# A change to a kernel

A Trainium2 kernel in raw Bass. Each change is traced through the code before it is run; then its result is given, and at the end why.

## The inputs

The reference program's inputs, by name, type and shape:

~~~text
x: float32 [8, 128, 256]
fside_S2_0: float32 [128]
ctx_2048: float32 [8, 128, 256]
L0_attn_W_q: float32 [256, 256]
L0_attn_W_kv: float32 [256, 256]
L0_attn_W_o: float32 [256, 256]
L0_xattn_k: float32 [16, 256]
L0_ffn_W1: float32 [8, 256, 512]
L0_ffn_b1: float32 [8, 512]
L0_ffn_W2: float32 [8, 512, 512]
L0_ffn_b2: float32 [8, 512]
L0_ffn_W3: float32 [8, 512, 256]
L0_ffn_b3: float32 [8, 256]
L0_ffn_Wg: float32 [256, 8]
L0_ffn_bg: float32 [8]
L1_attn_Wqa: float32 [256, 192]
L1_attn_Wqb: float32 [192, 2048]
L1_attn_Wkva: float32 [256, 128]
L1_attn_Wkvb: float32 [64, 3072]
L1_attn_Wo: float32 [2048, 256]
L1_xattn_wq: float32 [256, 256]
L1_xattn_bq: float32 [256]
L1_xattn_wkv: float32 [512, 256]
L1_xattn_bkv: float32 [512]
L1_xattn_wp: float32 [256, 256]
L1_xattn_bp: float32 [256]
L1_ffn_w_gate: float32 [1024, 256]
L1_ffn_w_up: float32 [1024, 256]
L1_ffn_w_down: float32 [256, 1024]
~~~

## The kernel

This version passes the check below. Parts that the changes do not touch are left out, as marked.

~~~python
from contextlib import ExitStack
import numpy as np
import concourse.bass as bass
from concourse import mybir
P = 128
NT = 8
D = 256
DC = D // P
NE = 8
FH = 512
FC = FH // P
CH = 8
# ... lines 13 to 16 left out
H4 = 16
QL = 192
S4 = float(np.float32(P) ** np.float32(-0.5))
SLOTS = 2 * P
PAIRS = NT
SINGLES = NE - 1
ET = PAIRS + SINGLES
ROWS = PAIRS * SLOTS + SINGLES * P
TILE = [j // 2 + PAIRS * (j % 2) for j in range(ET)]
# ... lines 26 to 33 left out
F16 = mybir.dt.float16
# ... lines 35 to 38 left out
def shape_constants():
# ... lines 40 to 47 left out
    for h in range(16):
        for k in range(8):
            s = slice(16 * h, 16 * h + 16)
# ... lines 51 to 69 left out
    parts["before"] = np.tile(np.tril(np.ones((NE, NE))).reshape(1, -1), (P, 1))
# ... lines 71 to 75 left out
    return np.concatenate(list(parts.values()), 1).astype(np.float32), at
CONST_AT = shape_constants()[1]
def decoder_kernel(nc, a, out):
    with ExitStack() as ctx:
        named = {}
        def sem(name):
            if name not in named:
                named[name] = ctx.enter_context(nc.semaphore(name))
            return named[name]
        def sb(name, shape, dt=F32, scope=ctx):
            return scope.enter_context(nc.sbuf_tensor(name, shape, dt))
        bank = [ctx.enter_context(nc.psum_tensor(f"bank{k}", [P, 512], F32)) for k in range(8)]
        ncol = max(hi for _, hi in CONST_AT.values())
        nlate = min(CONST_AT[name][0] for name in EARLY)
        const = sb("const", [P, nlate])
        cst = {name: const[:, lo:hi] for name, (lo, hi) in CONST_AT.items() if name not in EARLY}
        x = sb("x", [P, NT, D])
# ... lines 93 to 105 stand in the diff
        st = sb("st", [P, NT, 6])
        mv = sb("mv", [P, NT, 2])
# ... lines 108 to 121 left out
        sb3 = ExitStack()
        b3 = sb("b3", [NE, D], F32, sb3)
        sb3.close()
        bv5 = sb("bv5", [P, D], F32)
        swg = ExitStack()
        wg = sb("wg", [P, DC, NE], F32, swg)
        swg.close()
# ... lines 129 to 154 left out
        sx = ExitStack()
        xn = sb("xn", [P, NT, D], F32, sx)
        xnT = sb("xnT", [P, DC, NT, P], F32, sx)
        sx.close()
        sx = ExitStack()
        sb("xn_place", [P, NT, D], F32, sx)
        combT = sb("combT", [NE, NT, P], F32, sx)
        sx.close()
        sx = ExitStack()
        xg = sb("xg", [P, 2, 2, D], F32, sx)
        xgT = sb("xgT", [P, 2, 2, DC, SLOTS], F16, sx)
        yb = sb("yb", [P, 2, 2, D], F32, sx)
        hf = sb("hf", [P, 2, 2 * SLOTS], F32, sx)
        sx.close()
        sb("row_place", [P, 2, NT, D])
        s3 = ExitStack()
        WE = 2 * 2 * FH + FC * D + 2 * FH
        wraw = sb("wraw", [P, 2, WE // 2], F32, s3)
        s3e = ExitStack()
        early = sb("early", [P, NE // 2, 2, WE], F16, s3e)
        const12 = sb("const12", [P, ncol - nlate], F32, s3e)
        cst.update({name: const12[:, lo - nlate:hi - nlate] for name, (lo, hi) in CONST_AT.items() if name in EARLY})
        s1, s2 = ExitStack(), ExitStack()
# ... lines 178 to 193 left out
        s1.close()
# ... lines 195 to 201 left out
        wvT = sb("wvT", [P, H4, 64], F32, s2)
        wo4b = sb("wo4b", [P, H4 // 2, D], F32, s2)
        s2.close()
        s3e.close()
        wsp = sb("wsp", [P, NE, 2, WE], F16, s3)
        h1 = sb("h1", [P, 2, FC, SLOTS], F16, s3)
        h2 = sb("h2", [P, 2, FC, SLOTS], F16, s3)
        s4w = ExitStack()
        wqa = sb("wqa", [P, DC, 2 * P], F32, s4w)
        wkva = sb("wkva", [P, DC, P], F32, s4w)
        s4w.close()
# ... lines 213 to 219 stand in the diff
        ew = sb("ew", [P, 2, DC, D], F32)
        kx2 = sb("kx2", [P, DC, NT, 2, P], F32)
        vpad = sb("vpad", [P, NT, H4, 32], F32)
        bkm = sb("bkm", [P, DC, 2], F32)
        bq5 = sb("bq5", [P, DC], F32)
        bp5 = sb("bp5", [P, D], F32)
        eqf = sb("eqf", [P, 4, D], F32)
# ... lines 227 to 234 stand in the diff
        rk = sb("rk", [P, 2, 64], F32, s4)
        rq = sb("rq", [P, 2, 2, 4, 64], F32, s4)
        qs = sb("qs", [P, 2, H4, P], F32, s4)
        qT = sb("qT", [P, 2, H4, P], F32, s4)
        sm = sb("sm", [P, 2, H4, P], F32, s4)
        nm = sb("nm", [P, 2, H4], F32, s4)
        rsum = sb("rsum", [P, 2, H4], F32, s4)
        rinv = sb("rinv", [P, 2, H4], F32, s4)
        sy = ExitStack()
# ... lines 244 to 250 stand in the diff
        xiT = sb("xiT", [P, DC, NT, P], BF16, s56)
        fw = sb("fw", [P, 3, 2048], F32, s56)
# ... lines 253 to 262 left out
        i5 = sb("i5", [P, 2, H4], F32, s5)
# ... lines 264 to 269 left out
        s5.close()
        s6 = ExitStack()
# ... lines 272 to 277 left out
        fhT = sb("fhT", [P, 2, 8, P], BF16, s6)
# ... lines 279 to 284 stand in the diff
        W2 = slice(2048, 4096)
# ... lines 286 to 298 left out
        def prep4_moves():
            yield wab[:, 0].rearrange("p h n -> p (h n)"), bank[5][:]
            yield wab[:, 1].rearrange("p h n -> p (h n)"), bank[6][:]
# ... lines 302 to 308 stand in the diff
        block = ctx.enter_context(nc.Block())
        @block.sync
        def _(sp):
# ... lines 312 to 342 left out
            for i, name in enumerate(("L0_ffn_b1", "L0_ffn_b2")):
                sp.dma_start(b12[32 * i:32 * i + 32, :], a[name].rearrange("e (c p) -> (e c) p", p=P)).then_inc(sem("gate_loaded"), 16)
            for e in range(NE):
# ... lines 346 to 350 left out
                if e == 2:
# ... lines 352 to 354 left out
                    sp.dma_start(wo4b[:], a["L1_attn_Wo"][P * H4 // 2:].rearrange("(h v) n -> v h n", v=P)).then_inc(sem("w4p_loaded"), 16)
                    sp.wait_ge(sem("skip_added"), 4)
                    sp.dma_start(wo4a[:], a["L1_attn_Wo"][0:P * H4 // 2].rearrange("(h v) n -> v h n", v=P)).then_inc(sem("w4p_loaded"), 16)
# ... lines 358 to 367 left out
            sp.wait_ge(sem("prep4_psum"), 8)
# ... lines 369 to 380 stand in the diff
                    sp.wait_ge(sem("xgT_psum"), j + 1)
                    rows_in(j + 2)
                rows_out(j)
            sp.wait_ge(sem("l3_psum"), ET)
            sp.wait_ge(sem(f"gathered{NT // 2 - 1}"), 16 * 4)
            for i, name in enumerate(("L1_xattn_wq", "L1_xattn_wp")):
# ... lines 387 to 391 left out
            for i, (name, c) in enumerate((("L1_ffn_w_gate", 8), ("L1_ffn_w_up", 8), ("L1_ffn_w_down", 2))):
# ... lines 393 to 398 left out
        def _(pool):
# ... lines 400 to 402 left out
            def split_low(k):
                e, half = k // 2, k % 2
                cols = slice(2048 * half, 2048 * half + 2048)
                if k < POOL_HALVES:
                    pool.wait_ge(sem("w_hi_pool"), k + 1)
                else:
                    pool.wait_ge(sem("w_hi"), k - POOL_HALVES + 1)
                for q in range(QUARTERS):
                    part = slice(cols.start + 512 * q, cols.start + 512 * q + 512)
                    last = nc.gpsimd.tensor_tensor(wsp[:, e, 1, part], wraw[:, half, 512 * q:512 * q + 512], wsp[:, e, 0, part], ALU.subtract)
                last.then_inc(sem("w_split"), 1)
            for k in range(POOL_HALVES):
                pool.wait_ge(sem("w_loaded_odd" if k % 2 else "w_loaded_even"), (16 if k % 2 else 32) * (k // 2 + 1))
                for q in range(QUARTERS):
                    part = slice(2048 * (k % 2) + 512 * q, 2048 * (k % 2) + 512 * q + 512)
                    last = nc.gpsimd.tensor_copy(wsp[:, k // 2, 0, part], wraw[:, k % 2, 512 * q:512 * q + 512])
# ... lines 419 to 421 left out
            for lo, hi in ((0, 12), (12, ROWS // P)):
                pool.dma_start(xs[P * lo:P * hi, :].rearrange("(b p) d -> p b d", p=P), zeros[:, 0:hi - lo]).then_inc(sem("zero_filled"), 16)
# ... lines 424 to 426 left out
            for h in range(HG):
                if h >= 2:
                    pool.wait_ge(sem("conv_psum"), 2 * (h - 1))
                for c in range(DC):
                    g = slice(CH * h, CH * h + CH)
# ... lines 432 to 439 left out
            pool.wait_ge(sem("route_ready"), 4)
# ... lines 441 to 446 stand in the diff
                for r in range(2):
# ... lines 448 to 460 left out
            def divide(i, j):
                u, hs = j // 4, slice(4 * (j % 4), 4 * (j % 4) + 4)
# ... lines 463 to 465 left out
            def pair4(i, after):
                for j in range(8):
                    if after is not None and j >= 1:
                        rope_q(after, (j - 1) // 4, (j - 1) % 4)
                    if j >= 2:
                        divide(i, j - 2)
                if after is not None:
                    rope_q(after, 1, 3)
# ... lines 474 to 488 left out
        def _(act):
            def preload(function):
                nc.scalar.activation(unread[:], cst["ident"][0:1, 0:1], function)
            def deviation(n, lo=0, hi=NT):
                act.wait_ge(sem("ln_var"), n)
                if n < 4:
                    nc.scalar.activation(sd[:, lo:hi], ve[:, lo:hi], ACT.Sqrt).then_inc(sem("ln_sd"), 1)
                else:
                    nc.scalar.activation(sd[:, lo:hi], ve[:, lo:hi], ACT.Ln).then_inc(sem("ln_log"), 1)
                    act.wait_ge(sem("ln_log"), n - 3)
                    nc.scalar.activation(rs[:].rearrange("p t k -> p k t")[:, 0, lo:hi], sd[:, lo:hi], ACT.Exp, scale=-0.5).then_inc(sem("ln_sd"), 1)
            def xnT_copies(s):
                for half in range(2):
                    act.wait_ge(sem("xnT_psum"), 4 * (s - 1) + 2 * half + 1)
                    nc.scalar.copy(xnT[:, 0, 4 * half:4 * half + 4, :].rearrange("p t s -> p (t s)"), bank[2 * half][:]).then_inc(sem("xnT_act"), 1)
            def split_high(k):
                e, half = k // 2, k % 2
                act.wait_ge(sem("w_loaded_odd" if half else "w_loaded_even"), (16 if half else 32) * (e + 1))
                nc.scalar.copy(wsp[:, e, 0, 2048 * half:2048 * half + 2048], wraw[:, half, :]).then_inc(sem("w_hi"), 1)
            deviation(1)
            act.wait_ge(sem("prep1_psum"), 1)
            nc.scalar.copy(woT[:].rearrange("p c n -> p (c n)"), bank[4][:]).then_inc(sem("prep1_ready"), 1)
            for c in range(DC):
                act.wait_ge(sem("prep1_psum"), c + 2)
                nc.scalar.copy(toF[:, c, :], bank[5 + c][:]).then_inc(sem("prep1_ready"), 1)
            xnT_copies(1)
            def norms(half):
                act.wait_ge(sem("ss_done"), 4 * half + 4)
                cols = slice(P * half, P * half + P)
                nc.scalar.activation(sn[:, cols], ss[:, cols], ACT.Sqrt).then_inc(sem("norm_ready"), 1)
            for t in range(NT):
# ... lines 520 to 523 left out
                nc.scalar.copy(qk[:, t, :], bank[t % 4][:]).then_inc(sem("qk_ready"), 1)
# ... lines 525 to 527 left out
            nc.scalar.copy(toO[:, 0:2, :].rearrange("p c n -> p (c n)"), bank[7][:]).then_inc(sem("prep1_ready"), 1)
            act.wait_ge(sem("prep1_psum"), 5)
            nc.scalar.copy(toO[:, 2, :], bank[4][:, 0:D]).then_inc(sem("prep1_ready"), 1)
            nc.scalar.copy(identb[:], cst["ident"]).then_inc(sem("prep1_ready"), 1)
            norms(1)
            for t in range(NT):
# ... lines 534 to 536 left out
                nc.scalar.copy(kqT[:, t % 4, :], bank[4 + t % 4][:]).then_inc(sem("kqT_ready"), 1)
# ... lines 538 to 544 left out
            nc.scalar.copy(bT[:], bank[4][:, 0:64]).then_inc(sem("gate_act"), 1)
# ... lines 546 to 554 left out
            for k in range(2):
                act.wait_ge(sem("gate_psum"), k + 4)
                nc.scalar.copy(combT[:, 4 * k:4 * k + 4, :].rearrange("p t s -> p (t s)"), bank[5 + k][0:NE, :]).then_inc(sem("gate_act"), 1)
            moves4 = list(prep4_moves())
            def prep(lo, hi):
                for k in range(lo, hi):
                    act.wait_ge(sem("prep4_psum"), k + 1)
                    nc.scalar.copy(*moves4[k]).then_inc(sem("prep4_act"), 1)
# ... lines 563 to 569 left out
            act.sem_inc(sem("h1_f32"), CREDIT)
            act.sem_inc(sem("h2_f32"), CREDIT)
            act.sem_inc(sem("y_ready"), CREDIT)
# ... lines 573 to 576 left out
            def hidden(layer, j):
                n, u = SIZES[j], j % 2
                e = act.value_load(eid[0:1, TILE[j]:TILE[j] + 1], min_val=0, max_val=NE - 1)
                nc.scalar.copy(be[:, layer - 1, u, :], bT[:, bass.ds(e * FC + 32 * (layer - 1), FC)]).then_inc(sem("bias_ready"), 1)
                act.wait_ge(sem("bias_ready"), 2 * j + layer)
                for p in range(2):
                    act.wait_ge(sem(f"l{layer}_psum"), 2 * j + p + 1)
                    act.wait_ge(sem("h2_lo" if layer == 1 else "h1_lo"), 2 * j + p + 1)
# ... lines 585 to 588 left out
            def expert_out(j):
                n, u = SIZES[j], j % 2
                act.wait_ge(sem("l3_psum"), j + 1)
                act.wait_ge(sem(f"y{u}_stored"), j // 2 * 16 + 16)
                nc.scalar.copy(yb[:, u, 0:n // P].rearrange("p b d -> p (b d)"), bank[4 + u][:, 0:D * n // P]).then_inc(sem("y_ready"), 1)
# ... lines 594 to 600 stand in the diff
                    hidden(1, j + 1)
                expert_out(j)
            nc.scalar.preload_act_table_set("natural_log_exp_and_others")
            def xnT_pair(i):
                act.wait_ge(sem("xnT_psum"), 12 + i + 1)
                nc.scalar.copy(xnT[:, :, 2 * i:2 * i + 2, :].rearrange("p c t s -> p c (t s)"),
# ... lines 607 to 619 left out
            xnT_pair(0)
            deviation(5, 2, 4)
# ... lines 622 to 629 stand in the diff
            def exps(i, u, g):
                act.wait_ge(sem("nm_ready"), i * 8 + (4 * u + g + 1))
# ... lines 632 to 634 left out
            def queries(i, j):
                u, g = j // 4, j % 4
                act.wait_ge(sem("q4_psum"), i * 8 + (j + 1))
                nc.scalar.copy(qs[:, u, 4 * g:4 * g + 4, :].rearrange("p h n -> p (h n)"), bank[1 + g % 2][:]).then_inc(sem("q4_copied"), 1)
            def pair4(i, after):
                for j in range(8):
                    u, g = j // 4, j % 4
                    act.wait_ge(sem("t4_psum"), i * 8 + (j + 1))
                    nc.scalar.copy(qT[:, u, 4 * g:4 * g + 4, :].rearrange("p h n -> p (h n)"), bank[3 + g % 2][:]).then_inc(sem("qT_ready"), 1)
                    if j == 0:
                        act.wait_ge(sem("kT_psum"), i + 1)
                        nc.scalar.copy(kT[:].rearrange("p u s -> p (u s)"), bank[0][:, 2 * P:4 * P]).then_inc(sem("kT_ready"), 1)
                    if after is not None:
                        if j == 0:
                            query_latents(after)
                        else:
                            queries(after, j - 1)
                    if j >= 2:
                        exps(i, (j - 2) // 4, (j - 2) % 4)
                if after is not None:
                    queries(after, 7)
                exps(i, 1, 2)
                exps(i, 1, 3)
# ... lines 658 to 664 stand in the diff
            xnT_pair(1)
            queries(0, 0)
# ... lines 667 to 683 left out
            nc.scalar.copy(ewT[:].rearrange("p w c n -> p (w c n)"), bank[6][:].bitcast(BF16)).then_inc(sem("prep5_act"), 1)
            act.wait_ge(sem("prep5_psum"), 10)
            nc.scalar.copy(ewb[:], bank[7][:, 0:D]).then_inc(sem("prep5_act"), 1)
# ... lines 687 to 689 left out
            def xiT_copy(s):
                act.wait_ge(sem("xiT_psum"), 2 * (s - 5) + 1)
                nc.scalar.copy(xiT[:, 0].rearrange("p t s -> p (t s)"), bank[4 if s == 5 else 0][:].bitcast(BF16)).then_inc(sem("xiT_ready"), 1)
# ... lines 693 to 698 left out
            for half in range(2):
                act.wait_ge(sem("prep5_psum"), half + 11)
                nc.scalar.copy(sx5[:, 4 * half:4 * half + 4, :].rearrange("p t s -> p (t s)"), bank[half][:]).then_inc(sem("prep5_act"), 1)
# ... lines 702 to 709 left out
            def most_turned(p):
                act.wait_ge(sem("nT_psum"), p + 1)
                nc.scalar.copy(n4s[:, p % 2, :], bank[0][:, 0:P]).then_inc(sem("nT_ready"), 1)
# ... lines 713 to 718 left out
            def sums_out(p):
                act.wait_ge(sem("pv5_psum"), p + 1)
                nc.scalar.copy(oTs[:, p % 2, :], bank[4][:]).then_inc(sem("oTs_ready"), 1)
            def outputs5(p):
                act.wait_ge(sem("oiT_psum"), p + 1)
                nc.scalar.copy(oiT[:, p % 2].rearrange("p c s -> p (c s)"), bank[5][:, 0:P].bitcast(BF16)).then_inc(sem("oiT_ready"), 1)
# ... lines 725 to 736 left out
            def ternary_copy(k):
# ... lines 738 to 740 left out
                nc.scalar.copy(dst, b16).then_inc(sem("w6T_ready"), 1)
# ... lines 742 to 756 left out
            def turned(i, u):
                act.wait_ge(sem("fhT_psum"), i * 2 + (u + 1))
                nc.scalar.copy(fhT[:, u].rearrange("p c s -> p (c s)"), bank[6][:].bitcast(BF16)).then_inc(sem("fhT_ready"), 1)
# ... lines 760 to 771 left out
        def _(dve):
# ... lines 773 to 777 left out
            def rsqrt_refined(v, root, r, tmp):
                if root is not None:
# ... lines 780 to 792 left out
            def normalise(s, n, lo, hi):
                for t in range(lo, hi):
                    dve.wait_ge(sem("ln_stats"), NT * (s - 1) + t + 1)
                    nc.vector.bn_aggr(mv[:, t, :], st[:, t, :]).then_inc(sem("ln_mean"), 1)
                dve.wait_ge(sem("ln_mean"), NT * (s - 1) + hi)
                nc.vector.tensor_scalar(ve[:, lo:hi], mv[:, lo:hi, 1], EPS, None, ALU.add).then_inc(sem("ln_var"), 1)
                dve.wait_ge(sem("ln_sd"), n)
                r2 = rs[:].rearrange("p t k -> p k t")
                rsqrt_refined(ve[:, lo:hi], sd[:, lo:hi] if n < 4 else None, r2[:, :, lo:hi], nw[:, :, lo:hi])
                for t in range(lo, hi):
                    nc.vector.tensor_scalar(xn[:, t, :], x[:, t, :], mv[:, t, 0:1], rs[:, t, 1:2], ALU.subtract, ALU.mult).then_inc(sem("xn_ready"), 1)
# ... lines 804 to 814 left out
            def inverse_norms(half):
                cols = slice(P * half, P * half + P)
# ... lines 817 to 849 left out
            for k in range(4):
                two = slice(2 * k, 2 * k + 2)
# ... lines 852 to 854 left out
            for k in range(4):
                two = slice(2 * k, 2 * k + 2)
# ... lines 857 to 861 left out
            for h in range(HG):
                g = slice(CH * h, CH * h + CH)
# ... lines 864 to 890 left out
            nc.vector.tensor_tensor(lg[:], lg[:], gm[:].unsqueeze(2).to_broadcast([P, NT, NE]), ALU.subtract).then_inc(sem("route_ready"), 1)
# ... lines 892 to 925 left out
            burst((nc.vector.scalar_tensor_tensor(cum[:, 1, 1:NE + 1], cum[:, 0, 1:NE + 1], -2.0 / SLOTS, cum[:, 1, 1:NE + 1], ALU.mult, ALU.add),
                   nc.vector.tensor_tensor(seg[:, 0, :], cum[:, 0, 1:NE + 1], cum[:, 0, 0:NE], ALU.subtract),
# ... lines 928 to 931 left out
            then(nc.vector.tensor_tensor(seg[:, 2, :], seg[:, 2, :], cum[:, 0, 1:NE + 1], ALU.subtract))
# ... lines 933 to 944 left out
            def split_low(k):
                cols = slice(2048 * (k % 2), 2048 * (k % 2) + 2048)
                dve.wait_ge(sem("w_hi"), k - POOL_HALVES + 1)
                nc.vector.tensor_tensor(wsp[:, k // 2, 1, cols], wraw[:, k % 2, :], wsp[:, k // 2, 0, cols], ALU.subtract).then_inc(sem("w_split_dve"), 1)
            for k in range(10, 14):
                split_low(k)
            for k in range(4):
# ... lines 952 to 960 stand in the diff
                n, u = SIZES[j], j % 2
                hi, lo = (packed(xgT[:, u], n)[:, part].rearrange("p c n -> p (c n)") for part in range(2))
                dve.wait_ge(sem("xgT_psum"), j + 1)
                nc.vector.tensor_copy(hi, bank[6][:, 0:DC * n]).then_inc(sem("xgT_hi"), 1)
                dve.wait_ge(sem("xgT_hi"), j + 1)
                nc.vector.tensor_tensor(lo, bank[6][:, 0:DC * n], hi, ALU.subtract).then_inc(sem("xgT_split"), 1)
            def split_hidden(layer, j):
                n = SIZES[j]
                h = packed((h1 if layer == 1 else h2)[:], n)
                for p in range(2):
                    hi, lo = (h[:, part, 2 * p:2 * p + 2, :].rearrange("p f n -> p (f n)") for part in range(2))
                    dve.wait_ge(sem(f"h{layer}_f32"), 2 * j + p + (1 + CREDIT))
                    nc.vector.tensor_copy(hi, hf[:, p, 0:2 * n]).then_inc(sem("h_hi"), 1)
                    dve.wait_ge(sem("h_hi"), 4 * j + 2 * layer + p - 1)
                    nc.vector.tensor_tensor(lo, hf[:, p, 0:2 * n], hi, ALU.subtract).then_inc(sem(f"h{layer}_lo"), 1)
# ... lines 976 to 978 left out
            for j in range(ET):
                split_hidden(2, j)
                if j + 1 < ET:
                    split_hidden(1, j + 1)
                if j + 2 < ET:
                    split_rows(j + 2)
            dve.wait_ge(sem("l3_psum"), ET)
# ... lines 986 to 989 left out
            for k in range(4):
                dve.wait_ge(sem("prep5_psum"), k + 1)
                nc.vector.tensor_tensor(vpad[:, 2 * k:2 * k + 2, :, 0:16], bank[VALUE_BANKS[k]][:].rearrange("p (t h d) -> p t h d", t=2, d=16),
                                        bv5[:].rearrange("p (h d) -> p h d", d=16).unsqueeze(1).to_broadcast([P, 2, H4, 16]), ALU.add).then_inc(sem("v5_ready"), 1)
# ... lines 994 to 1007 left out
            def project_head(p):
                dve.wait_ge(sem("o_psum"), p + 1)
                heads = bank[1][:].rearrange("p (h d) -> p h d", h=H4)
                then(nc.vector.reciprocal(i5[:, p % 2, :].unsqueeze(2), heads[:, :, 16:17]))
                nc.vector.tensor_tensor(o5[:, p % 2, :].rearrange("p (h d) -> p h d", h=H4), heads[:, :, 0:16],
                                        i5[:, p % 2, :].unsqueeze(2).to_broadcast([P, H4, 16]), ALU.mult).then_inc(sem("o5_read"), 1)
                dve.wait_ge(sem("o5_read"), p + 1)
            def project_rest(p):
# ... lines 1016 to 1018 left out
                then(nc.vector.tensor_scalar(oq[:, p % 2, :], o5[:, p % 2, :], osc[:, p, 2:3], ROUND, ALU.mult, ALU.add))
# ... lines 1020 to 1025 stand in the diff
                sn_ = cst["sin"].rearrange("p (f two) -> p f two", two=2)
                turned = rk[:, 1].rearrange("p (f two) -> p f two", two=2)
# ... lines 1028 to 1035 left out
            dve.sem_inc(sem("pT_ready"), 2)
            dve.sem_inc(sem("x4_added"), 1)
# ... lines 1038 to 1043 stand in the diff
                then(nc.vector.tensor_scalar(dst_scale, largest, 1.0 / 127.0, 1e-8 if floor else EPS, ALU.mult, ALU.max if floor else ALU.add))
                then(nc.vector.reciprocal(dst_inverse, dst_scale))
            def quantise_weights(part):
                ew4 = ew[:].rearrange("p w c n -> p (w c) n")
                if part == 0:
# ... lines 1049 to 1051 left out
                elif part == 1:
# ... lines 1053 to 1056 left out
                elif part == 2:
# ... lines 1058 to 1064 left out
            def pair4(i, after):
                for j, (u, g) in enumerate(steps):
                    hs = slice(4 * g, 4 * g + 4)
                    dve.wait_ge(sem("s4_psum"), i * 8 + (j + 1))
                    nc.vector.scalar_tensor_tensor(sm[:, u, hs, :], bank[5 + g % 2][:].rearrange("p (h n) -> p h n", h=4), S4, causal,
# ... lines 1070 to 1083 stand in the diff
                quantise_weights(i)
# ... lines 1085 to 1090 stand in the diff
                dve.wait_ge(sem("pt4_psum"), i * 8 + (j + 1))
                nc.vector.tensor_copy(pT[:, u, 4 * g:4 * g + 4, :].rearrange("p h n -> p (h n)"), bank[3 + g % 2][:]).then_inc(sem("pT_ready"), 1)
            for i in range(NT // 2):
# ... lines 1094 to 1205 left out
        def _(pe):
# ... lines 1207 to 1223 left out
            for ic in range(DC):
                for w, src in enumerate((wq, wkv)):
# ... lines 1226 to 1239 left out
            for part in range(3):
                dst = (bank[7][:, 0:D], bank[7][:, D:2 * D], bank[4][:, 0:D])[part]
                for oc in range(DC):
                    last = nc.tensor.matmul(dst, cst["inverse"][:, 384 * oc + P * part:384 * oc + P * part + P], woT[:, oc, :],
                                            start=(oc == 0), stop=(oc == DC - 1))
                if part:
# ... lines 1246 to 1254 left out
            for t in range(NT):
# ... lines 1256 to 1259 left out
                for part in range(2):
                    nc.tensor.matmul(b[:, P * part:P * part + P], qk[:, t, D + P * part:D + P * part + P], cst["upper"], start=True, stop=True)
                for part in range(2):
                    last = nc.tensor.transpose(b[:, D + P * part:D + P * part + P], qk[:, t, P * part:P * part + P], ident)
# ... lines 1264 to 1300 left out
            for k, m in enumerate(("upper", "ones")):
# ... lines 1302 to 1314 left out
            for j in range(8):
                for k in range(2):
                    rows = slice(64 * k, 64 * k + 64)
                    last = nc.tensor.matmul(bank[5 + k][:, 64 * j:64 * j + 64], wqbT[rows, j, 0:P], wkT[rows, j, :], start=True, stop=True)
                    if j == 7:
                        last.then_inc(sem("prep4_psum"), 1)
            pe.wait_ge(sem("prep4_act"), 1)
            for j in range(8):
                for k in range(2):
                    rows = slice(64 * k, 64 * k + 64)
                    last = nc.tensor.matmul(bank[7 - 2 * k][rows, 64 * j:64 * j + 64], wqbT[rows, j, P:QL], wkT[rows, j, :], start=True, stop=True)
                    if j == 7:
# ... lines 1327 to 1339 stand in the diff
                pe.wait_ge(sem(f"xg{u}_loaded"), j // 2 * 16 + 16)
# ... lines 1341 to 1345 left out
            def expert_weights(e, cols, chunks):
                return [wsp[:, bass.ds(e, 1), part, cols].rearrange("p e (c n) -> p (e c) n", c=chunks) for part in range(2)]
            passes = ((0, 0), (0, 1), (1, 0))
            def layer(n_layer, j, e):
# ... lines 1350 to 1352 left out
                for p in range(2):
                    b = bank[2 * (n_layer - 1) + p]
                    pe.wait_ge(sem(f"h{n_layer}_f32"), 2 * j + p + 1)
                    for f in range(2 * p, 2 * p + 2):
                        for c in range(chunks):
                            if n_layer == 1:
                                pe.wait_ge(sem("xgT_split"), j + 2)
                            elif f == 0:
                                pe.wait_ge(sem("h1_lo"), 2 * j + c // 2 + 1)
                            for a_, b_ in passes:
                                last = nc.tensor.matmul(b[:, n * (f % 2):n * (f % 2) + n], w[a_][:, c, P * f:P * f + P], inp[:, b_, c, :],
                                                        start=(c == 0 and a_ + b_ == 0), stop=(c == chunks - 1 and a_ == 1))
                    last.then_inc(sem(f"l{n_layer}_psum"), 1)
            def layer3(j, e):
                n = SIZES[j]
                w = expert_weights(e, W3, FC)
                rows = packed(h2[:], n)
                pe.wait_ge(sem("y_ready"), j + 1)
                for b in range(n // P):
                    for c in range(FC):
                        if b == 0:
                            pe.wait_ge(sem("h2_lo"), 2 * j + c // 2 + 1 + CREDIT)
                        for a_, b_ in passes:
                            last = nc.tensor.matmul(bank[4 + j % 2][:, D * b:D * b + D], rows[:, b_, c, P * b:P * b + P], w[a_][:, c, :],
                                                    start=(c == 0 and a_ + b_ == 0), stop=(c == FC - 1 and a_ == 1))
# ... lines 1378 to 1386 left out
            for j in range(ET):
                e, e_next = e_next, expert_of(j + 1) if j + 1 < ET else None
                layer(2, j, e)
                if j + 1 < ET:
                    layer(1, j + 1, e_next)
                layer3(j, e)
                if j + 2 < ET:
# ... lines 1394 to 1403 left out
            pe.wait_ge(sem("y_ready"), ET + CREDIT)
            for k in range(4):
# ... lines 1406 to 1408 left out
                for ic in range(DC):
                    last = nc.tensor.matmul(bank[KEY_BANKS[k]][:], wkvT[:, ic, P * c:P * c + P],
# ... lines 1411 to 1417 stand in the diff
                    for k in range(2):
# ... lines 1419 to 1439 left out
            def four_heads(b):
                return b.rearrange("p (h w n) -> p h w n", h=4, w=2)
# ... lines 1442 to 1456 stand in the diff
                if j < 2:
# ... lines 1458 to 1465 left out
            def scores(i, u, g):
                pe.wait_ge(sem("qT_ready"), i * 8 + (4 * u + g + 1))
                pe.wait_ge(sem("kT_ready"), i + 1)
# ... lines 1469 to 1480 left out
                last.then_inc(sem("pt4_psum"), 1)
# ... lines 1482 to 1490 stand in the diff
                pairs = pT[:, u].rearrange("p (j odd) s -> p odd j s", odd=2)
                for k in range(2):
                    for odd in range(2):
# ... lines 1494 to 1502 stand in the diff
                turn_q(i, 0, 0)
                turn_keys(i)
                turn_q(i, 0, 1)
                if after is not None:
                    pe.wait_ge(sem("kT_ready"), i + 1)
                    latents(after)
                for j in range(1, 8):
# ... lines 1510 to 1512 left out
                    if after is not None:
                        if j % 2:
                            queries_low(after, j - 1)
                        queries_high(after, j - 1)
# ... lines 1517 to 1519 left out
                if after is not None:
                    queries_high(after, 7)
                turn_p(i, 1, 0)
                values(i, 0, after)
# ... lines 1524 to 1530 stand in the diff
                    turn_kv(after, 0)
                output(i, 0, 0, 4)
                output(i, 0, 4, 8)
# ... lines 1534 to 1540 stand in the diff
                    turn_kv(after, 1)
                output(i, 1, 6, 8)
# ... lines 1543 to 1601 left out
            def queries_keys(p):
# ... lines 1603 to 1613 left out
                for c in range(DC):
                    for r in range(4):
                        rows = slice(32 * r, 32 * r + 32)
                        last = nc.tensor.matmul(bank[r][:, D * c:D * c + D], q5T[rows, c, p, :], kx2[rows, c, p].rearrange("p a s -> p (a s)"), start=True, stop=True)
# ... lines 1618 to 1622 left out
            def keys_queries(p):
# ... lines 1624 to 1630 left out
                for j in range(4):
                    c, par = j // 2, j % 2
                    for r in range(4):
                        rows = slice(32 * r, 32 * r + 32)
                        nc.tensor.matmul(bank[4 + r][:, P * j:P * j + P], kx2[rows, c, p, par, :], q5T[rows, c, p, :], start=True, stop=False)
                    for r in range(4):
                        rows = slice(32 * r, 32 * r + 32)
                        last = nc.tensor.matmul(bank[4 + r][:, P * j:P * j + P], cst["spot"][rows, P * j:P * j + P], n4s[rows, p % 2, :], start=False, stop=True)
# ... lines 1639 to 1706 left out
            def gate_up(i, u, before):
                for k in range(4):
                    if k == 2 and before is not None:
# ... lines 1710 to 1739 left out
def kernel(**inputs):
# ... lines 1741 to 1754 left out
    wqb = by_half(inputs["L1_attn_Wqb"].reshape(QL, H4, P).transpose(1, 2, 0))
    wkvb = inputs["L1_attn_Wkvb"].reshape(64, H4, 192).transpose(1, 2, 0)
    wk = by_half(wkvb[:, 0:64])
    host["wqbT"] = np.ascontiguousarray(wqb[:, :, 0:64].transpose(0, 2, 1, 3).reshape(P, 8 * QL))
# ... lines 1759 to 1773 left out
~~~

## The check

Each version is built for the chip and then run in the instruction-level simulator with its race detector on. The run must end, and the outputs must be finite and agree with the reference within bounds. A version can fail by a data race, a semaphore race, a deadlock, NaN or inf, wrong values, a read of memory that it has not written, or a refusal by the build. The simulator fills memory that was never written with NaN and refuses most reads of bytes that still belong to an earlier tile. The race detector takes semaphore waits and drains, with what follows from them, as order. Queue order serves between TensorE's matmuls and transposes, except in the row-tile case below; on another engine it does not order a compute instruction's write after an earlier compute instruction's read, whatever the distance. It also counts as data races, when nothing orders them, two engines on one PSUM bank and 32-partition quadrant, reads included; two matmuls from different row tiles of one tiling mode into one bank and quadrant; and two Pool instructions in which different Q7 cores both read or both write the same 16 partitions, the cores being counted from each operand's start partition. A wait on an engine's compute instruction covers its earlier compute instructions. Most reads of SBUF or PSUM bytes last written under another tensor's name are refused, padding included.

## Change 1, to the kernel above

~~~diff
--- before.py
+++ after.py
@@ -93,13 +93,16 @@
         s2c = ExitStack()
         cx = sb("cx", [P, NT, D], F32, s2c)
         s2c.close()
-        wo4a = sb("wo4a", [P, H4 // 2, D])
-        wvo = wo4a
+        s4o = ExitStack()
+        wo4a = sb("wo4a", [P, H4 // 2, D], F32, s4o)
+        s4o.close()
+        wvo = sb("wvo", [P, H4 // 2, 2, D], F16)
         sc = ExitStack()
         cxT = sb("cxT", [P, DC, NT, P], F32, sc)
         sc.close()
         sc = ExitStack()
         wab = sb("wab", [P, 3, 8, 64], F32, sc)
+        rope_wab = wab
         sb("wab_rest", [P, 512], F32, sc)
         sc.close()
         sb("context_place", [P, DC, NT, P])
@@ -213,7 +216,7 @@
         s3.close()
         s4 = ExitStack()
         sq4 = ExitStack()
-        wqb = sb("wqb", [P, 3, 2, 8, 64], F32, sq4)
+        wqb = sb("wqb", [P, 2, 3, 2, 8, 64], F16, sq4)
         wkvT = sb("wkvT", [P, DC, 512], F32, sq4)
         sq4.close()
         wraw_end = sb("wraw_end", [P, 2, DC, 8, P])
@@ -227,8 +230,7 @@
         eqi = sb("eqi", [P, 4, D], BF16)
         esc = sb("esc", [P, 3, 4], F32)
         ediag = sb("ediag", [P, DC, P], F32)
-        ql0 = sb("ql0", [P, 2, P], F32, s4)
-        ql1 = sb("ql1", [P, 2, P], F32, s4)
+        ql = sb("ql", [P, 2, 2, 2, P], F16, s4)
         kvT = sb("kvT", [P, 2, P], F32, s4)
         kvr = sb("kvr", [P, 2, P], F32, s4)
         kT = sb("kT", [P, 2, P], F32, s4)
@@ -244,7 +246,7 @@
         yg = sb("yg", [P, NT, 2, D], F32, sy)
         sy.close()
         pT = sb("pT", [P, 2, H4, P], F32, s4)
-        oT = sb("oT", [P, 2, H4 // 2, P], F32, s4)
+        oT = sb("oT", [P, 2, 2, H4 // 2, P], F16, s4)
         s4.close()
         s56, s5 = ExitStack(), ExitStack()
         xi = sb("xi", [P, NT, D], BF16, s56)
@@ -279,6 +281,7 @@
         s6.close()
         s56.close()
         CREDIT = 2
+        TILE_LOWS = 2 * ET
         VALUE_BANKS, KEY_BANKS, QUERY_BANKS = (6, 7, 0, 1), (2, 6, 7, 1), (6, 7, 4, 5)
         W1 = slice(0, 1024)
         W3 = slice(1024, 2048)
@@ -302,7 +305,7 @@
             yield wab[0:64, 2].rearrange("p h n -> p (h n)"), bank[7][0:64, :]
             yield wab[64:P, 2].rearrange("p h n -> p (h n)"), bank[5][64:P, :]
             for k, b in enumerate((6, 7, 5, 6)):
-                yield wvo[:, 2 * k:2 * k + 2, :].rearrange("p j n -> p (j n)"), bank[b][:]
+                yield wvo[:, 2 * k:2 * k + 2, 0, :], bank[b][:].rearrange("p (j n) -> p j n", j=2)
         def packed(halves, n):
             count = halves.shape[2]
             return halves.rearrange("p a c n -> p a (c n)")[:, :, 0:count * n].rearrange("p a (c n) -> p a c n", c=count)
@@ -369,12 +372,13 @@
             sp.dma_start(wqa[:], a["L1_attn_Wqa"].rearrange("(c p) n -> p c n", p=P)).then_inc(sem("w4_loaded"), 16)
             sp.dma_start(wkva[:], a["L1_attn_Wkva"].rearrange("(c p) n -> p c n", p=P)).then_inc(sem("w4_loaded"), 16)
             sp.wait_ge(sem("w_split_dve"), 6)
-            sp.dma_start(wqb[:, :, 1].rearrange("p c h n -> p c (h n)"), a["wqb_rope"].rearrange("p (c n) -> p c n", c=3)).then_inc(sem("w4_loaded"), 16)
             sp.dma_start(wkvT[:], a["wkvT"].rearrange("(c p) n -> p c n", p=P)).then_inc(sem("context5_loaded"), 16)
             sp.dma_start(bv5[:], a["L1_xattn_bkv"][D:2 * D].partition_broadcast(P)).then_inc(sem("context5_loaded"), 16)
             with nc.allow_non_contiguous_dma(reason="one value per partition"):
                 sp.dma_start(bk5[:], a["L1_xattn_bkv"][0:D].rearrange("(c p) -> p c", p=P)).then_inc(sem("context5_loaded"), 16)
             sp.wait_ge(sem("wab_moved"), 1)
+            sp.dma_start(wab[:].rearrange("p c h n -> p c (h n)"), a["wqb_rope"].rearrange("p (c n) -> p c n", c=3)).then_inc(sem("w4_loaded"), 16)
+            sp.wait_ge(sem("wab_moved"), 3)
             sp.dma_start(cxT[:].rearrange("p c t s -> p (c t s)"), a["ctxT"]).then_inc(sem("cxT_loaded"), 16)
             for j in range(ET):
                 if j + 2 < ET:
@@ -441,6 +445,14 @@
             for t in range(NT):
                 for r in range(2):
                     pool.indirect_dma_start(xs[:, :], bass.IndirectOffsetOnAxis(ap=pos[:, r, t:t + 1], axis=0), xn[:, t, :], None).then_inc(sem("scattered"), 16)
+            fold, turn = (wqb[:, :, :, half].rearrange("p a c h n -> p a c (h n)") for half in range(2))
+            staged = wab[:].rearrange("p c h n -> p c (h n)")
+            pool.wait_ge(sem("w_hi"), 13)
+            nc.gpsimd.tensor_tensor(fold[:, 1], staged, fold[:, 0], ALU.subtract).then_inc(sem("wab_moved"), 1)
+            pool.wait_ge(sem("w4_loaded"), 48)
+            nc.gpsimd.tensor_copy(turn[:, 0], staged).then_inc(sem("wab_moved"), 1)
+            pool.wait_ge(sem("wab_moved"), 2)
+            nc.gpsimd.tensor_tensor(turn[:, 1], staged, turn[:, 0], ALU.subtract).then_inc(sem("wab_moved"), 1)
             pool.wait_ge(sem("y0_stored"), 16 * (ET // 2 + 2))
             pool.wait_ge(sem("y1_stored"), 16 * (ET // 2 + 1))
             for t in range(NT):
@@ -594,7 +606,7 @@
             preload(ACT.Gelu)
             hidden(1, 0)
             act.wait_ge(sem("w_split_dve"), 6)
-            nc.scalar.copy(wqb[:, :, 0].rearrange("p c h n -> p c (h n)"), wab[:].rearrange("p c h n -> p c (h n)")).then_inc(sem("wab_moved"), 1)
+            nc.scalar.copy(wqb[:, 0, :, 0].rearrange("p c h n -> p c (h n)"), wab[:].rearrange("p c h n -> p c (h n)")).then_inc(sem("w_hi"), 1)
             for j in range(ET):
                 hidden(2, j)
                 if j + 1 < ET:
@@ -622,8 +634,7 @@
             act.sem_inc(sem("q4_copied"), 2)
             def query_latents(i):
                 act.wait_ge(sem("lat_psum"), i + 1)
-                nc.scalar.copy(ql0[:].rearrange("p u s -> p (u s)"), bank[0][:, 0:2 * P])
-                nc.scalar.copy(ql1[:].rearrange("p u s -> p (u s)"), bank[0][:, 2 * P:4 * P]).then_inc(sem("lat_copied"), 1)
+                nc.scalar.copy(ql[:, 0].rearrange("p w u s -> p (w u s)"), bank[0][:]).then_inc(sem("lat_copied"), 1)
             def key_latents(i, u):
                 act.wait_ge(sem("kv_psum"), i * 2 + (u + 1))
                 nc.scalar.copy(kvT[:, u, :], bank[0][:, 0:P]).then_inc(sem("kvT_ready"), 1)
@@ -658,7 +669,7 @@
                 for u in range(2):
                     for k in range(2):
                         act.wait_ge(sem("pv_psum"), i * 4 + (2 * u + k + 1))
-                        nc.scalar.copy(oT[:, u, 4 * k:4 * k + 4, :].rearrange("p h n -> p (h n)"), bank[7 if k == 0 else 0][:]).then_inc(sem("oT_ready"), 1)
+                        nc.scalar.copy(oT[:, u, 0, 4 * k:4 * k + 4, :].rearrange("p h n -> p (h n)"), bank[7 if k == 0 else 0][:]).then_inc(sem("oT_ready"), 1)
                     if after is not None:
                         key_latents(after, u)
             query_latents(0)
@@ -952,9 +963,12 @@
                 dve.wait_ge(sem("gate_psum"), k + 6)
                 xt = x[:, 2 * k:2 * k + 2, :].rearrange("p t d -> p (t d)")
                 nc.vector.tensor_tensor(xt, xt, bank[k][:], ALU.add).then_inc(sem("b3_added"), 1)
+            for k, (hi, b) in enumerate(list(prep4_moves())[4:]):
+                dve.wait_ge(sem("prep4_act"), k + 5)
+                nc.vector.tensor_tensor(wvo[:, 2 * k:2 * k + 2, 1, :], b, hi, ALU.subtract).then_inc(sem("b3_added"), 1)
             split_low(14)
             split_low(15)
-            dve.wait_ge(sem("b3_added"), 4)
+            dve.wait_ge(sem("b3_added"), 8)
             dve.sem_inc(sem("h2_lo"), CREDIT)
             dve.sem_inc(sem("xgT_split"), 1)
             def split_rows(j):
@@ -1020,6 +1034,14 @@
                 if p >= 2:
                     dve.wait_ge(sem("oiT_psum"), p - 1)
                 nc.vector.tensor_scalar(oi[:, p % 2, :], oq[:, p % 2, :], -ROUND, None, ALU.add).then_inc(sem("oi_ready"), 1)
+            def latents_low(i):
+                dve.wait_ge(sem("lat_copied"), i + 1)
+                nc.vector.tensor_tensor(ql[:, 1].rearrange("p w u s -> p (w u s)"), bank[0][:], ql[:, 0].rearrange("p w u s -> p (w u s)"),
+                                        ALU.subtract).then_inc(sem("h1_lo"), 1)
+            def heads_low(i, u, k):
+                dve.wait_ge(sem("oT_ready"), i * 4 + (2 * u + k + 1))
+                hi, lo = (oT[:, u, part, 4 * k:4 * k + 4, :].rearrange("p h n -> p (h n)") for part in range(2))
+                nc.vector.tensor_tensor(lo, bank[7 if k == 0 else 0][:], hi, ALU.subtract).then_inc(sem("h2_lo"), 1)
             def rope_k(i, u):
                 kv = bank[0][:, P:2 * P]
                 pe_ = kv[:, 64:128].rearrange("p (f two) -> p f two", two=2)
@@ -1038,6 +1060,8 @@
             for i in range(NT // 2):
                 add_experts(i)
                 normalise(4, 4 + i, 2 * i, 2 * i + 2)
+                if i == 1:
+                    latents_low(0)
                 if i >= 2:
                     rope_k(0, i - 2)
             def scales(dst_scale, dst_inverse, largest, floor):
@@ -1070,14 +1094,19 @@
                                                    ALU.mult, ALU.add).then_inc(sem("s4_masked"), 1)
                     dve.wait_ge(sem("s4_masked"), i * 8 + (j + 3))
                     nc.vector.tensor_reduce(nm[:, u, hs], sm[:, u, hs, :], AX.X, ALU.max, negate=True).then_inc(sem("nm_ready"), 1)
+                    if j == 0 and after is not None:
+                        latents_low(after)
                     if j >= 2:
                         invert(i, j - 2)
                     if j >= 3:
                         copy_pT(i, j - 3)
                 invert(i, 6)
                 invert(i, 7)
-                for j in range(5, 8):
+                for j in range(5, 7):
                     copy_pT(i, j)
+                for half in range(2):
+                    heads_low(i, 0, half)
+                copy_pT(i, 7)
                 if after is None:
                     for t in range(NT - 2):
                         stats(5, t)
@@ -1085,6 +1114,9 @@
                 for u in range(2):
                     if after is not None:
                         rope_k(after, u)
+                    if u == 0:
+                        heads_low(i, 1, 0)
+                        heads_low(i, 1, 1)
                     add_tile(i, u)
             def copy_pT(i, j):
                 u, g = steps[j]
@@ -1327,13 +1359,15 @@
                         last.then_inc(sem("prep4_psum"), 1)
             for k, b in enumerate((6, 7, 5, 6)):
                 pe.wait_ge(sem("prep4_act"), k + 2)
+                if k == 3:
+                    pe.wait_ge(sem("b3_added"), 5)
                 for j in range(2):
                     for odd in range(2):
                         h = 4 * k + 2 * j + odd
                         last = nc.tensor.matmul(bank[b][64 * odd:64 * odd + 64, D * j:D * j + D], wvT[:, h, :], (wo4a, wo4b)[h // 8][:, h % 8, :], start=True, stop=True)
                 last.then_inc(sem("prep4_psum"), 1)
             pe.wait_ge(sem("prep4_act"), 8)
-            pe.wait_ge(sem("b3_added"), 4)
+            pe.wait_ge(sem("b3_added"), 8)
             pe.wait_ge(sem("route_ready"), 5)
             def turn_rows(j):
                 n, u = SIZES[j], j % 2
@@ -1411,7 +1445,7 @@
                                             cxT[:, ic, 4 * half:4 * half + 4, :].rearrange("p t s -> p (t s)"), start=(ic == 0), stop=(ic == DC - 1))
                 last.then_inc(sem("prep5_psum"), 1)
             pe.wait_ge(sem("w4_loaded"), 48)
-            pe.wait_ge(sem("wab_moved"), 1)
+            pe.wait_ge(sem("wab_moved"), 3)
             def turn_pair(i):
                 pe.wait_ge(sem("xn_ready"), 3 * NT + 2 * i + 2)
                 for c in range(DC):
@@ -1442,15 +1476,19 @@
             def queries_low(i, j):
                 u = j // 4
                 if j == 0:
-                    pe.wait_ge(sem("lat_copied"), i + 1)
+                    pe.wait_ge(sem("h1_lo"), TILE_LOWS + i + 1)
                 pe.wait_ge(sem("q4_copied"), i * 8 + (j + 2))
-                for k in range(2):
-                    a_, rows = 4 * (j % 4 // 2), slice(64 * k, 64 * k + 64)
-                    nc.tensor.matmul(four_heads(bank[1 + k][:]), ql1[rows, u, :], wqb[rows, 2, :, a_:a_ + 4, :].rearrange("p w h n -> p h w n"), start=True, stop=False)
+                for a, w in passes:
+                    for k in range(2):
+                        a_, rows = 4 * (j % 4 // 2), slice(64 * k, 64 * k + 64)
+                        nc.tensor.matmul(four_heads(bank[1 + k][:]), ql[rows, a, 1, u, :], wqb[rows, w, 2, :, a_:a_ + 4, :].rearrange("p w h n -> p h w n"),
+                                         start=(a + w == 0), stop=False)
             def queries_high(i, j):
                 u, k, a_ = j // 4, j % 2, 4 * (j % 4 // 2)
-                nc.tensor.matmul(four_heads(bank[1 + k][:]), ql0[:, u, :], wqb[:, k, :, a_:a_ + 4, :].rearrange("p w h n -> p h w n"),
-                                 start=False, stop=True).then_inc(sem("q4_psum"), 1)
+                for a, w in passes:
+                    last = nc.tensor.matmul(four_heads(bank[1 + k][:]), ql[:, a, 0, u, :], wqb[:, w, k, :, a_:a_ + 4, :].rearrange("p w h n -> p h w n"),
+                                            start=False, stop=(a == 1))
+                last.then_inc(sem("q4_psum"), 1)
             def turn_q(i, u, g):
                 pe.wait_ge(sem("roped"), i * 8 + (4 * u + g + 1))
                 j = 4 * u + g
@@ -1482,9 +1520,9 @@
             def values(i, u, after):
                 pe.wait_ge(sem("x4_added"), i * 2 + (u + 1))
                 if after is None:
-                    pe.wait_ge(sem("oT_ready" if u else "kT_ready"), i * 4 + 2 if u else i + 1)
+                    pe.wait_ge(sem("h2_lo" if u else "kT_ready"), TILE_LOWS + CREDIT + i * 4 + 2 if u else i + 1)
                 elif u == 0:
-                    pe.wait_ge(sem("lat_copied"), after + 1)
+                    pe.wait_ge(sem("h1_lo"), TILE_LOWS + after + 1)
                 else:
                     pe.wait_ge(sem("kvr_ready"), after * 2 + 1)
                 pe.wait_ge(sem("pT_ready"), i * 8 + (4 * u + 6))
@@ -1494,9 +1532,10 @@
                         last = nc.tensor.matmul(bank[7 if k == 0 else 0][64 * odd:64 * odd + 64, :], kvr[:, u, 0:64], pairs[:, odd, 4 * k:4 * k + 4, :], start=True, stop=True)
                     last.then_inc(sem("pv_psum"), 1)
             def output(i, u, lo, hi):
-                pe.wait_ge(sem("oT_ready"), i * 4 + (2 * u + 1 + (lo >= 4)))
+                pe.wait_ge(sem("h2_lo"), TILE_LOWS + CREDIT + i * 4 + (2 * u + 1 + (lo >= 4)))
                 for j in range(lo, hi):
-                    last = nc.tensor.matmul(bank[7][:, 0:D], oT[:, u, j, :], wvo[:, j, :], start=(j == 0), stop=(j == H4 // 2 - 1))
+                    for a, w in passes:
+                        last = nc.tensor.matmul(bank[7][:, 0:D], oT[:, u, a, j, :], wvo[:, j, w, :], start=(j + a + w == 0), stop=(j == H4 // 2 - 1 and a == 1))
                 if hi == H4 // 2:
                     last.then_inc(sem("out4_psum"), 1)
             def pair4(i, after):
@@ -1524,7 +1563,7 @@
                 turn_p(i, 1, 1)
                 turn_p(i, 1, 2)
                 if after is not None:
-                    pe.wait_ge(sem("oT_ready"), i * 4 + 2)
+                    pe.wait_ge(sem("h2_lo"), TILE_LOWS + CREDIT + i * 4 + 2)
                     key_latents(after, 0)
                 turn_p(i, 1, 3)
                 if after is not None:
@@ -1534,7 +1573,7 @@
                 values(i, 1, after)
                 output(i, 1, 0, 4)
                 if after is not None:
-                    pe.wait_ge(sem("oT_ready"), i * 4 + 4)
+                    pe.wait_ge(sem("h2_lo"), TILE_LOWS + CREDIT + i * 4 + 4)
                     key_latents(after, 1)
                 output(i, 1, 4, 6)
                 if after is not None:
~~~

### Trace

1. Hunks in order.
 - `wo4a` goes into scope `s4o`, and `wvo` becomes its own F16 [P,8,2,256] tensor. `rope_wab` names `wab`.
 - `wqb` becomes F16 with a hi/lo axis. `ql0`/`ql1` become `ql` F16, and `oT` becomes F16 hi/lo.
 - `TILE_LOWS = 30`. The `wvo` moves target part 0.
 - SP: the rope DMA goes to `wab` after `wab_moved` 1, and cxT waits for `wab_moved` 3.
 - Pool: three ops on `wab`/`wqb`, waits `w_hi` 13 and `w4_loaded` 48, three increments of `wab_moved`.
 - ACT: the fold copy increments `w_hi`, `query_latents` is one copy, and `oT` copies go to part 0.
 - DVE: four `wvo` lows on `b3_added`, `latents_low` on `h1_lo`, `heads_low` on `h2_lo`, and new call places in the start loop and in `pair4`.
 - PE: waits `b3_added` 5 and 8 and `wab_moved` 3, three-pass queries and output, and waits moved to `h1_lo`/`h2_lo`.

2. Space. `wo4a` is 8·256·4 = 8192 B and `wvo` 8·2·256·2 = 8192 B. `wqb` was 3072·4 = 12288 B and is 6144·2 = 12288 B. `ql` is 1024·2 = 2048 B against 2·1024 B. `oT` is 4096·2 = 8192 B against 2048·4 B. Nothing moves.

3. Does a `wvo` write hit a `wo4a` row still to be read? Rows of both are 1024 B. The k=0 matmuls read heads 0–3, then `wvo` rows 0–1 are written. k=1 reads heads 4–7 (bytes 4096–8191), while the writes so far touch only 0–2047. k=2 and k=3 read `wo4b`. Bank 6 is reused at k=3, where `pe.wait_ge(sem("b3_added"), 5)` waits for four x adds and the first low. Disjoint bytes and that wait close it. Whether ACT's left-out order puts the last `prep` move before `split_high(13)` is not printed, so nothing is claimed there.

4. `wqb` staging. ACT writes fold part 0 after `w_split_dve` 6 and increments `w_hi`. The Pool waits for 13, which fits twelve ACT splits plus this copy if POOL_HALVES is 4 (its line is left out). Pool op 1 reads `wab`, `wab_moved` = 1, and the rope DMA overwrites `wab`. `w4_loaded` reaches 48, op 2 gives 2, op 3 waits for 2 and gives 3. cxT then overwrites `wab`, and PE waits for 3. All operands are SBUF, so GpSimd's lack of PSUM access does not matter. The chain has no loop, since the third `w4_loaded` DMA is issued before SP waits for 3.

5. Counts. `split_hidden(1, j)` gives `h1_lo` 2·15 = 30. `h2_lo` gets 30 plus CREDIT 2 = 32. `latents_low(0)` makes `h1_lo` 31, as `queries_low(0, 0)` asks. `heads_low(0,0,0)` makes `h2_lo` 33, as `output(0,0,0,4)` asks: 30+2+0+1 = 33. These agree.

6. Query matmuls. `passes` gives (0,0),(0,1),(1,0); start holds only for the first, and stop in the high part only for (1,0). The two 64-row tiles write banks 1 and 2 separately. `ql[:, 0]` as (w u s) takes 512 columns of bank 0, the old `ql0` then `ql1`. The values are in place.

7. First half of `pair4(0, 1)` on DVE. Does `heads_low(0,0,*)` stall the queue against `turn_p`? PE runs `values(0,0,1)` on `pT_ready` 6, met by four copies plus the credit of 2. It then runs `turn_p(1,1)` and `turn_p(1,2)` and waits for `h2_lo` 34. DVE copies j=5 and j=6 first, then makes both lows (33, 34), then copies j=7, whose `turn_p(1,3)` PE issues after that wait. The placement before `copy_pT(i, 7)` closes this.

8. Second half, tile u=1. DVE in the u loop at u=0 runs `rope_k(1, 0)`, then `heads_low(0, 1, 0)`, `heads_low(0, 1, 1)`, and only then `add_tile(0, 0)`. `heads_low(0,1,0)` begins with `dve.wait_ge(sem("oT_ready"), i * 4 + (2 * u + k + 1))`, that is 3. ACT makes the third `oT` copy after `pv_psum` 3, and `pv_psum` 3 comes from `values(0, 1, 1)` on PE.

9. What does `values(0, 1, 1)` need? Its first line is `pe.wait_ge(sem("x4_added"), i * 2 + (u + 1))`, that is 2. The printed credit is `dve.sem_inc(sem("x4_added"), 1)`, so one more increment is needed. The body of `add_tile` is left out, but the banks confirm the meaning: `output(0,0,...)` accumulates in `bank[7][:, 0:D]`, `add_tile(0,0)` must take the result out, and `values(0,1,...)` overwrites bank 7. Its other waits, `kvr_ready` and `pT_ready`, do not cover that read, so the passing kernel relied on `x4_added` 2 meaning that `add_tile(0,0)` is done.

10. Can another increment break the loop? With one increment per tile, `values(1,0)` needs 3 = 1 + two tiles of pair 0, and `values(3,1)` needs 8 = 1 + seven tiles. The sequence fits one credit plus one per `add_tile` exactly. So DVE holds at `oT_ready` 3 with `add_tile(0,0)` behind it. PE holds at `x4_added` 2 with the matmuls that lead to `pv_psum` 3 behind it. ACT holds at `pv_psum` 3. The Trainium skill describes the VectorE queue as strict FIFO, so `add_tile(0,0)` cannot overtake the stalled subtraction.

11. Other pairs. A middle pair i=1 would show the same cycle: DVE on `oT_ready` 7, PE on `x4_added` 4 with the count at 3. The last pair i=3 would too: 15 against 8 with the count at 7. The cycle is met at i=0, so later ones are not reached.

12. Initial `latents_low(0)`: it follows `normalise(4, 5, 2, 4)`, and ACT's `query_latents(0)` follows `deviation(5, 2, 4)`, so those printed lines form no cycle. PE's first key-latent write to bank 0 is in left-out lines.

13. Weighing. The staging, the `wvo` overlay and the counts hold on the printed lines. The DVE–PE–ACT cycle in the first pair occurs on every schedule, because it follows from program order on in-order queues. The forecast is that the run stops in `pair4(0, 1)`, with DVE waiting in `heads_low(0, 1, 0)`.

Verdict before the run: it deadlocks (chance of passing: 4 in 100).

### Result

The version deadlocked.

~~~text
DeadlockException: Deadlock detected!
simulate(): machine quiescent with 42 timeline(s) still parked — deadlock:
  core 0 I-12066: parked on SemWait { wait: SyncWait { sync_type: semaphore, id: 128, ant_name: Some("x4_added"), wait_mode: sem_ge_imm, wait_value: Some(2), wait_reg: None }, receive_overhead_ns: 12 }
  core 0 I-1836: parked on SemWait { wait: SyncWait { sync_type: semaphore, id: 191, ant_name: Some("pv_psum"), wait_mode: sem_ge_imm, wait_value: Some(3), wait_reg: None }, receive_overhead_ns: 8 }
[cut]
~~~

## Trying a fix

Steps 8 to 10 found the fault: PE parks on `x4_added` 2 in `values(0, 1, 1)`, and ACT on `pv_psum` 3. The message is cut before DVE's wait. `add_tile(i, 0)` must precede both lows, which must precede `rope_k(after, 1)`, because `key_latents(after, 1)` waits for them.

~~~diff
--- before.py
+++ after.py
@@ -1115,8 +1115,8 @@
                     if after is not None:
                         rope_k(after, u)
+                    add_tile(i, u)
                     if u == 0:
                         heads_low(i, 1, 0)
                         heads_low(i, 1, 1)
-                    add_tile(i, u)
             def copy_pT(i, j):
                 u, g = steps[j]
~~~

`add_tile(i, 0)` needs only tile 0's output, whose lows are already made, so it can release `values(i, 1, after)`. The lows then supply counts 3 and 4 of the pair before `rope_k(after, 1)`. All four pairs get this order, and no count or space changes. A race at start around `latents_low(0)` and bank 0, or in the left-out order of the `wvo` overlay, may have been hidden, but a pass is more likely. Chance of passing: 77 in 100.

The patched version passed the check.

The pass confirms that all four pairs finish in the simulator; the patched version was not run on a chip. The patch cures the fault and adds no order beyond need, since `values(i, 1, after)` already waits for `add_tile(i, 0)`. No part of the change is given up, and no other printed place shows the slip. That `add_tile(i, 0)` needs only tile 0's output was a guess at its left-out body, which the pass fits.

## Why change 1 failed

The rule that decides the case is in-order issue on each engine together with the code's own waits: an instruction must not wait for work that depends on an increment made behind it on the same queue. The Trainium skill on PSUM calls the ScalarE and VectorE queues strict FIFO and says that matmuls start and complete in program order. Before the change, no printed DVE line waited for `oT_ready` ahead of `add_tile(i, 0)`. A chip would hang on the same cycle (not run).

The trace in hindsight. The forecast was right, and by the real cause. Steps 8 to 10 decided it and hold. Step 9 inferred the increment of `x4_added` from the bank 7 accumulation, since the body of `add_tile` is left out; the message and the repair bear that out. Step 4 rested on POOL_HALVES being 4, step 3 left ACT's hidden order open, and step 12 left the key-latent write to bank 0 open. The patched version keeps all of those lines, so its pass settles them for the simulator only. The cycles that step 11 names for later pairs were not reached in the failing run.

To carry over. When a new instruction that waits for another engine's work is put on an in-order engine queue, check whether an instruction behind it on that queue gives an increment that this work waits for, directly or through further engines, counting any starting credit.
